# A change to a kernel

A Trainium2 kernel in raw Bass. Each change is traced through the code before it is run; then its result is given, and at the end why.

## The inputs

From the reference program:

~~~python
kernel_name = 'mk_recurrent_d1_jaxref_r4_34a3f0'
~~~

The reference program's inputs, by name, type and shape:

~~~text
L0_attn_x: float32 [4, 2048, 256]
L0_attn_Wq: float32 [256, 256]
L0_attn_bq: float32 [256]
L0_attn_Wk: float32 [256, 256]
L0_attn_bk: float32 [256]
L0_attn_Wv: float32 [256, 256]
L0_attn_bv: float32 [256]
L0_attn_gamma: float32 [1]
L0_ffn_w_gate: float32 [704, 256]
L0_ffn_w_up: float32 [704, 256]
L0_ffn_w_down: float32 [256, 704]
~~~

## The kernel

This version passes the check below. Parts that the changes do not touch are left out, as marked.

~~~python
from contextlib import ExitStack
import concourse.bass as bass
from concourse import mybir
from concourse.alu_op_type import AluOpType as ALU
ACT = mybir.ActivationFunctionType
AX = mybir.AxisListType
F32 = mybir.dt.float32
F16 = mybir.dt.float16
BF16 = mybir.dt.bfloat16
P = 128
D = 256
I = 704
# ... lines 13 to 17 left out
BLK = 16
XB = D // BLK
HB = I // BLK
CH = I // 2
CB = CH // BLK
KD = D // P
NCH = 2 * I // P
LOCH = NCH // 2
GUR = 2 * I // P
R0 = (GUR + 1) // 2
RING = 12
TRING = 14
# ... lines 30 to 34 left out
TIE = 1.0 + 2.0 ** -22
BIG = 2.0 ** 22
CUT = 1.5 * BIG
XSCALE = 256.0
WTOP = 1024.0
HTOP = 256.0
MTOP = 32768.0
def build(nc, x, Wq, bq, Wk, bk, Wv, bv, gamma, w_gate, w_up, w_down, out):
    xf = x.rearrange("b c d -> (b c) d").rearrange("(u p j) d -> u p (j d)", p=P, j=2)
    of = out.rearrange("b c d -> (b c) d").rearrange("(u p j) d -> u p (j d)", p=P, j=2)
    with ExitStack() as ctx:
        def sb(name, shape, dt=F32):
            return ctx.enter_context(nc.sbuf_tensor(name, shape, dt))
# ... lines 48 to 51 left out
        GU = ps("GU", [P, 2, 2, 512])
        TR = ps("TR", [P, 2, 1024], F16)
        DS = ps("DS", [P, 512])
        G = ps("G", [P, 512])
        id16 = sb("id16", [P, P], F16)
        id32 = sb("id32", [P, P])
        ones32 = sb("ones32", [P, P])
# ... lines 59 to 64 left out
        wqT = sb("wqT", [P, KD, D])
        wkT = sb("wkT", [P, KD, D])
# ... lines 67 to 74 left out
        wtop = sb("wtop", [2, 1])
        wdiag = sb("wdiag", [2, 2])
        wall = sb("wall", [P, 2])
        wbeta = sb("wbeta", [P, 2])
        wkap = sb("wkap", [P, 2])
        ws1 = sb("ws1", [P, 3 * 96], BF16)
        ws2 = sb("ws2", [P, 3 * 96], F16)
        xnat = sb("xnat", [P, RING, 2, 2 * D], F16)
# ... lines 83 to 97 left out
        xt = sb("xt", [P, 2, 2 * D])
# ... lines 99 to 103 left out
        h = sb("h", [P, 2, 2 * I])
# ... lines 105 to 112 left out
        hs2 = sb("hs2", [P, 2, 2 * HB], F16)
        ht = sb("ht", [P, 6 * D])
        hT = sb("hT", [P, 6 * D])
# ... lines 116 to 124 stand in the diff
        t1q, t1k, prod = HLs, As, wqkv
        tcol = sb("tcol", [P, 4])
# ... lines 127 to 133 stand in the diff
        gi = sb("gi", [P, 2])
        rt = sb("rt", [P, 2])
        mt = sb("mt", [P, 2, D + 1])
# ... lines 137 to 144 left out
        o = sb("o", [P, 2, 2 * D])
        xend = [xin[:, 0].rearrange("p j d -> p (j d)"), xin[:, 1].rearrange("p j d -> p (j d)"),
                xs[:, 0].rearrange("p j d -> p (j d)"), xs[:, 1].rearrange("p j d -> p (j d)"),
# ... lines 148 to 154 stand in the diff
        wn = xnat[:, RING - 9:RING, :, :].rearrange("p a b c -> p (a b c)")
        gun = [wn[:, q * GUR * D:(q + 1) * GUR * D] for q in range(2)]
        DN = I + 64
        dn = [[wn[:, 2 * GUR * D + (2 * q + n) * DN:2 * GUR * D + (2 * q + n + 1) * DN] for n in range(2)]
              for q in range(2)]
        names = """consts ones table w_in0 w_in1 w_in2 small_w x_in0 x_in1 stats aggr var_m var_e rstd nb_d xs_done xhi
            xlo xamax xss_d xrr_d xs1_d xs2_d xt_d xT_d xw_d xg_d xhiq xloq x_tr x_ev gu_d sil_d h_d ham_d
            hss_d hrr_d hmx_d hbe_d hbq_d hs1_d hs2_d hun_d ht_d hT_d hw_d hg_d hhiq hloq hA_tr hB_tr hA_ev
            hB_ev down_d g_d s_d y_d o_d xe_in0 xe_in1 xend_in out_d0 out_d1 wamax wmaxd wmax_tr wtopd walld wbet wkapd wssd wrrd
            ws1d ws2d wtd wTd wwd wgd whid wlod dupd w_tr w_ev wd_ev a_tr a_ev wvs_mm wvs_ev bpre gram_d
            gram_e1 gram_e2 sum_rd sum_ev lh_tr G_ev t1_mm t1_ev prod1 prod_d col_mm norm_mm tcol_d
            nrm1 nrm2 row_ev inv_d n_tr n_ev raw_mm raw_ev cs_mm cs_ev pm_mm den1 den2 den3 den4 gt_d gi_d rt_d
            tmp_d mt_d mtop_d top_mm kap1 kap_d unm_d m_tr r_tr mhi_d rhi_d mats""".split()
        S = {n: sem(n) for n in names}
        def wait(eng, name, value):
            if not (isinstance(value, int) and value <= 0):
                eng.wait_ge(S[name], value)
        def ring(t, u, n):
            if isinstance(u, int):
                return t[:, u % n]
            k = t[:, bass.ds(u % n, 1)]
            dims = "b c" if len(t.shape) == 4 else "b c d"
            return k.rearrange(f"p a {dims} -> p (a b) {dims[2:]}")
# ... lines 178 to 249 left out
        def w_units():
            out_ = []
            for r0, r1 in ((0, R0), (R0, GUR)):
                out_.append((wraw[:, r0 * D:r1 * D], [paired(gun[q][:, r0 * D:r1 * D]) for q in range(2)], (r1 - r0) * XB))
            off = [0, 64]
            both = [wn[:, 2 * GUR * D + 2 * q * DN:2 * GUR * D + 2 * (q + 1) * DN]
                    .rearrange("p (n i) -> p n i", n=2)[:, :, off[q]:off[q] + I] for q in range(2)]
            out_.append((draw, both, 4 * CB))
# ... lines 258 to 264 stand in the diff
                yield (wview[:, :, b0 // CB, b0 % CB * BLK:(b0 % CB + e - b0) * BLK],
# ... lines 266 to 273 stand in the diff
        def down_columns(n, c):
            if c < 6:
                return dn[0][n][:, c * P:(c + 1) * P]
            if c < NCH:
                return dn[0][n][:, c * P - I:(c + 1) * P - I]
            return dn[1][n][:, (c - NCH) * P:(c - NCH + 1) * P]
# ... lines 280 to 326 left out
        def _(pool):
            g = nc.gpsimd
            g.memset(id16[:, :], 0.0).then_inc(S["consts"], 1)
            g.memset(id32[:, :], 0.0).then_inc(S["consts"], 1)
# ... lines 331 to 337 left out
            def w_divide(z):
                src, _, blks = w_units()[z]
                pool.wait_ge(S["wrrd"], z + 1)
                if z == 2:
                    pool.wait_ge(S["wgd"], 1)
                g.tensor_tensor(paired_in_order(w_t[z][:, 0:blks * BLK]), in_order(src),
                                spread_in_order(wrr[:, 96 * z:96 * z + blks], blks), ALU.mult).then_inc(S["wtd"], 1)
            def x_rstd(p):
                u = p + LEADA
                wait(pool, "var_e", u + 1)
# ... lines 348 to 352 left out
            def x_low(p, k):
                u, q = p + LEADA, (k + LEADA) % 2
                wait(pool, "xhi", u + 1)
                slot = ring(xnat, u, RING)
                g.tensor_tensor(slot[:, :, D:2 * D], xs[:, q], slot[:, :, 0:D], ALU.subtract).then_inc(S["xlo"], 1)
            def x_divide(p, k):
                u, q = p + LEADA, (k + LEADA) % 2
                wait(pool, "xrr_d", u + 1)
                wait(pool, "xg_d", u - 1)
                g.tensor_tensor(paired_in_order(xt[:, q]), in_order(xs[:, q].rearrange("p j d -> p (j d)")),
# ... lines 363 to 376 stand in the diff
                    g.tensor_tensor(prod[:, z], t1[:, :, :], wT[:, :, :], ALU.mult).then_inc(S["prod1"], 1)
                    wait(pool, "prod1", 2 * b + z + 1)
                    g.tensor_tensor(prod[:, z, 0], prod[:, z, 0], prod[:, z, 1], ALU.add).then_inc(S["prod_d"], 1)
            def iteration(p, k, b=0, i=-1, tail=False, h_at=None):
                on = active(p, tail, h_at)
                if i == 3:
                    wait(pool, "gram_d", 2 * b + 2)
                if on["mb"]:
# ... lines 385 to 390 stand in the diff
                if on["o"]:
                    e, ko = p - LAGE - 1, (k + LAGE + 1) % 2
                    wait(pool, "y_d", 4 * e + 4)
                    if at_end(p):
                        pool.wait_ge(S["xend_in"], 16 * ENDS)
                        g.tensor_tensor(end_row(p), y[:, ko], end_row(p), ALU.add).then_inc(S["o_d"], 1)
                    else:
                        wait(pool, f"xe_in{ko}", 8 * (e - ko) + 16)
                        wait(pool, f"out_d{ko}", 8 * (e - ko) + 16)
                        g.tensor_tensor(o[:, ko], y[:, ko], xe[:, ko], ALU.add).then_inc(S["o_d"], 1)
# ... lines 401 to 417 left out
        def _(act):
            a = nc.scalar
            def w_abs(z):
                _, _, blks = w_units()[z]
                act.wait_ge(S["wtd"], z + 1)
                if z == 2:
                    act.wait_ge(S["wgd"], 1)
                a.activation(w_T[z][:, 0:blks * BLK], w_t[z][:, 0:blks * BLK], ACT.Abs, scale=BIG).then_inc(S["wTd"], 1)
            def gate_up_out(r):
                act.wait_ge(S["w_tr"], r + 1)
# ... lines 428 to 437 stand in the diff
                n = 4 * p + 2 * j + c
                wait(act, "gu_d", n + 1)
                wait(act, "h_d", n - 1)
                if isinstance(n, int) and n == 0:
                    act.wait_ge(S["wkapd"], 1)
                a.activation(sil[:, c], GU[:, c, 0, 0:CH], ACT.Silu, scale=wkap[:, 0:1]).then_inc(S["sil_d"], 1)
            def hidden_out(p, j):
# ... lines 445 to 447 left out
                a.copy(hqT[:, j, 0:6], TR[:, j, 0:6 * P].rearrange("p (c m) -> p c m", m=P)).then_inc(S["hA_ev"], 1)
                wait(act, "hB_tr", n + 1)
                a.copy(hqT[:, j, 6:NCH], TR[:, 1 - j, 0:5 * P].rearrange("p (c m) -> p c m", m=P)).then_inc(S["hB_ev"], 1)
            def xn_out(u, at, j, done):
                rows_ = ring(xnT, u, TRING)[:, j].rearrange("p (z m) t -> p z m t", m=KD)
                from_ = TR[:, j, 512:1024].rearrange("p (z m t) -> p z m t", z=2, m=KD)
                for m in range(KD):
                    last = a.activation(rows_[:, :, m], from_[:, :, m], ACT.Copy, accum_out=xsum[:, m, at + j:at + j + 1])
                last.then_inc(S[done], 1)
            def rows_out(p, k, j, n_on, e_on, b, i):
                q = (k + LEADT) % 2
                wait(act, "x_tr", 2 * (p + LEADT) + j + 1)
                wait(act, "gu_d", 4 * (p + LEADT - 1))
                last = a.copy(xqT[:, q, j], TR[:, j, 0:512].rearrange("p (c m) -> p c m", m=P))
                if not n_on:
                    last.then_inc(S["x_ev"], 1)
                    return
                if e_on:
                    wait(act, "s_d", 4 * (p - LAGE - 1) + 2 + 2 * j)
                if i == 1 and j == 0:
                    wait(act, "sum_ev", b + 1)
                xn_out(p + LEADN, (i + PB - 1) % PB * 2, j, "x_ev")
# ... lines 470 to 477 left out
            def x_abs(p, k):
                u, q = p + LEADB, (k + LEADB) % 2
                wait(act, "xt_d", u + 1)
                wait(act, "xg_d", u)
                a.activation(xT[:, :], xt[:, q], ACT.Abs, scale=BIG).then_inc(S["xT_d"], 1)
            def h_abs(p):
                wait(act, "ht_d", p)
                wait(act, "hg_d", p - 1)
                a.activation(hT[:, 0:2 * I], ht[:, 0:2 * I], ACT.Abs, scale=BIG).then_inc(S["hT_d"], 1)
            def x_stats(p):
                u = p + LEADA
                wait(act, "nb_d", u)
                wait(act, "aggr", 2 * u + 2)
                a.activation(nm[:, :], mv[:, :, 0], ACT.Copy, scale=-1.0).then_inc(S["var_m"], 1)
                a.activation(ve[:, :], mv[:, :, 1], ACT.Copy, bias=EPS_LN / XSCALE ** 2, scale=1.0 / XSCALE ** 2).then_inc(S["var_e"], 1)
            def x_high(p, k):
# ... lines 494 to 496 left out
                a.copy(xs1[:, q], xss[:, q]).then_inc(S["xs1_d"], 1)
            def h_high(p, k):
# ... lines 499 to 501 left out
                a.activation(hbq[:, :], hbe[:, :], ACT.Copy, scale=HTOP).then_inc(S["hbq_d"], 1)
                wait(act, "g_d", 2 * (u - 1))
                a.activation(hun[:, q], hmx[:, :], ACT.Copy, scale=wkap[:, 1:2]).then_inc(S["hun_d"], 1)
                wait(act, "hbq_d", u + 1)
                wait(act, "hhiq", 2 * (u - 1))
                for j in range(2):
                    own = slice(j * HB, (j + 1) * HB)
                    a.activation(hs1[:, q, own], hss[:, own], ACT.Copy, scale=hbq[:, j:j + 1]).then_inc(S["hs1_d"], 1)
            def x_norm(p, k):
                u, q = p + LEADA, (k + LEADA) % 2
                wait(act, "nb_d", u + 1)
                wait(act, "xlo", u - 1)
# ... lines 514 to 517 left out
                if isinstance(p, int) and p == 0:
                    act.wait_ge(S["w_tr"], GUR)
                if isinstance(p, int) and u == RING - 9 + 2 * GUR * D // (4 * D):
                    act.wait_ge(S["w_tr"], GUR + len(down_groups()))
                wait(act, "xs_done", u + 1)
                a.copy(ring(xnat, u, RING)[:, :, 0:D], xs[:, q]).then_inc(S["xhi"], 1)
            act.wait_ge(S["consts"], 3)
            a.activation(sil[:, 0, 0:4], half[:, :], ACT.Silu).then_inc(S["table"], 1)
            x_stats(-3)
            x_norm(-3, 1)
# ... lines 528 to 544 stand in the diff
                    a.copy(wdT[:, c0:c0 + nc_, n * P:(n + 1) * P],
                           TR[:, (i + j) % 2, 0:nc_ * P].rearrange("p (c m) -> p c m", m=P)).then_inc(S["w_ev"], 1)
            def iteration(p, k, b=0, i=-1, tail=False, h_at=None):
                on = active(p, tail, h_at)
# ... lines 549 to 558 stand in the diff
                if on["xb"]:
                    x_abs(p, k)
# ... lines 561 to 563 left out
                    h_high(p, k)
                if on["xf"]:
# ... lines 566 to 572 stand in the diff
                if on["m"]:
                    silu(p, 1, 0)
                down_out(p, 1)
                if on["h"]:
                    hidden_out(h_p, 1)
                if on["xa"]:
# ... lines 579 to 591 stand in the diff
            v = nc.vector
            v.memset(ones32[:, :], 1.0).then_inc(S["ones"], 1)
            v.memset(lift[:, :], 0.0).then_inc(S["bpre"], 1)
            v.memset(Rx[:, :], 0.0).then_inc(S["bpre"], 1)
            v.memset(wvx[:, :, D + 1:D + 2], 1.0).then_inc(S["bpre"], 1)
            for n in range(2):
                v.memset(dn[1][n][:, 0:64], 0.0).then_inc(S["dupd"], 1)
            dve.wait_ge(S["consts"], 4)
            v.tensor_copy(paired_in_order(perm16[:, :]), in_order(id16[:, :])).then_inc(S["ones"], 1)
            dve.wait_ge(S["bpre"], 3)
            v.memset(lift[0:1, :], XSCALE).then_inc(S["bpre"], 1)
            v.memset(lift[32:33, :], XSCALE).then_inc(S["bpre"], 1)
            def x_front(p, k):
                u, q = p + LEADA, (k + LEADA) % 2
                dve.wait_ge(S[f"x_in{q}"], 8 * (u - q) + 16)
                for j in range(2):
                    v.bn_stats(st[:, j], xin[:, q, j]).then_inc(S["stats"], 1)
            def x_var():
                for j in range(2):
                    v.bn_aggr(mv[:, j], st[:, j]).then_inc(S["aggr"], 1)
            def x_scales(p, k, part):
                u, q = p + LEADA, (k + LEADA) % 2
                if part == 0:
                    wait(dve, "xs_done", u + 1)
                    v.tensor_reduce(xam[:, :], xs[:, q].rearrange("p j (b k) -> p (j b) k", b=XB), AX.X, ALU.max, apply_absolute_value=True).then_inc(S["xamax"], 1)
                if part == 1:
                    wait(dve, "xamax", u + 1)
                    v.tensor_scalar(xss[:, q], xam[:, :], TIE / 6.0, 1e-12 * XSCALE, ALU.mult, ALU.max).then_inc(S["xss_d"], 1)
                if part == 2:
                    wait(dve, "xss_d", u + 1)
                    wait(dve, "xt_d", u)
                    v.reciprocal(xrr[:, :], xss[:, q]).then_inc(S["xrr_d"], 1)
                if part == 3:
                    wait(dve, "xs1_d", u + 1)
                    v.scalar_tensor_tensor(xs2[:, q], xss[:, q], 1.0, xs1[:, q], ALU.mult, ALU.subtract).then_inc(S["xs2_d"], 1)
            def x_round(p, k, part):
                u, q = p + LEADB, (k + LEADB) % 2
                if part == 0:
                    wait(dve, "xT_d", u + 1)
                    v.scalar_tensor_tensor(xt[:, q], xT[:, :], CUT, xt[:, q], ALU.max, ALU.subtract).then_inc(S["xw_d"], 1)
                if part == 1:
                    wait(dve, "xw_d", u + 1)
                    v.scalar_tensor_tensor(xg[:, :], xT[:, :], CUT, xt[:, q], ALU.max, ALU.subtract).then_inc(S["xg_d"], 1)
                if part == 2:
                    wait(dve, "xg_d", u + 1)
                    wait(dve, "xs2_d", u + 1)
                    wait(dve, "x_tr", 2 * (u - 1))
                    for part_, scales, done in ((1, xs1, "xhiq"), (0, xs2, "xloq")):
                        v.tensor_tensor(xq[:, q, :, part_], paired(xg[:, :]), spread(scales[:, q], 2 * XB),
                                        ALU.mult).then_inc(S[done], 1)
# ... lines 642 to 650 left out
            def h_scales(p, k, part):
                u, q = p, k
                if part == 0:
                    wait(dve, "h_d", 4 * u + 4)
                    v.tensor_reduce(per_block(ham[:, :]), paired_in_order(h[:, q]), AX.X, ALU.max,
                                    apply_absolute_value=True).then_inc(S["ham_d"], 1)
                if part == 1:
                    wait(dve, "ham_d", u + 1)
                    v.tensor_scalar(hss[:, :], ham[:, :], TIE / 6.0, 1e-12, ALU.mult, ALU.max).then_inc(S["hss_d"], 1)
                if part == 2:
                    wait(dve, "hss_d", u + 1)
                    v.reciprocal(hrr[:, q], hss[:, :]).then_inc(S["hrr_d"], 1)
            def h_parts(p, k, part):
                u, q = p - 1, (k + 1) % 2
                if part == 0:
                    wait(dve, "hun_d", u)
                    v.tensor_reduce(hmx[:, :], hss[:, :].rearrange("p (j b) -> p j b", j=2), AX.X, ALU.max).then_inc(S["hmx_d"], 1)
                if part == 1:
                    wait(dve, "hmx_d", u + 1)
                    wait(dve, "hbq_d", u)
                    v.reciprocal(hbe[:, :], hmx[:, :]).then_inc(S["hbe_d"], 1)
                if part == 2:
                    wait(dve, "hs1_d", 2 * u + 2)
                    for j in range(2):
                        own = slice(j * HB, (j + 1) * HB)
                        v.scalar_tensor_tensor(hs2[:, q, own], hss[:, own], hbq[:, j:j + 1], hs1[:, q, own],
                                               ALU.mult, ALU.subtract).then_inc(S["hs2_d"], 1)
# ... lines 678 to 712 left out
            def answer(b, step):
# ... lines 714 to 723 left out
                if step == "sums":
                    wait(dve, "x_ev", 2 * ((b + 1) * PB - 1))
                    v.tensor_reduce(ssum[:, :], xsum[:, :, :], AX.X, ALU.add).then_inc(S["sum_rd"], 1)
                    wait(dve, "sum_rd", b + 1)
                    v.tensor_scalar(scol[:, :], ssum[:, :], 1.0 / XSCALE, None, ALU.mult).then_inc(S["sum_ev"], 1)
                if step == "turn":
                    wait(dve, "lh_tr", b + 1)
                    v.tensor_tensor(Gs[:, :, :], G[:, :].rearrange("p (k n) -> p k n", k=KD), As[:, :, :], ALU.add).then_inc(S["G_ev"], 1)
# ... lines 732 to 739 left out
                if step == "cols":
                    wait(dve, "col_mm", b + 1)
                    v.tensor_tensor(tcol[:, :], G[:, 0:4], bcolc[:, :], ALU.add).then_inc(S["tcol_d"], 1)
                    v.tensor_tensor(tqrow[:, :], G[0:1, D:2 * D], cbq[:, :], ALU.add).then_inc(S["row_ev"], 1)
                    wait(dve, "tcol_d", b + 1)
                    v.tensor_tensor(nrm[:, :], tcol[:, :], bcol[:, :], ALU.mult).then_inc(S["nrm1"], 1)
                if step == "norms":
                    wait(dve, "norm_mm", b + 1)
                    wait(dve, "nrm1", b + 1)
                    v.tensor_tensor(nrm[:, :], G[:, 0:4], nrm[:, :], ALU.add).then_inc(S["nrm2"], 1)
# ... lines 750 to 756 left out
                if step == "tailor":
# ... lines 758 to 760 left out
                    v.tensor_copy(css[:, :], G[:, 0:4]).then_inc(S["cs_ev"], 1)
                    wait(dve, "cs_ev", b + 1)
                    v.scalar_tensor_tensor(den[:, :], tcol[:, 0:2], EPS_SUM, cs[:, :, 1], ALU.mult, ALU.add).then_inc(S["den1"], 1)
# ... lines 764 to 766 left out
                    v.tensor_scalar(den[:, :], den[:, :], float(D), None, ALU.add).then_inc(S["den3"], 1)
                    wait(dve, "den3", b + 1)
                    v.reciprocal(den[:, :], den[:, :]).then_inc(S["den4"], 1)
# ... lines 770 to 774 left out
                    for i in range(2):
                        v.scalar_tensor_tensor(mt[:, i, i * P:(i + 1) * P], wvs[:, i * P:(i + 1) * P], gt[:, i:i + 1], id32[:, :],
                                               ALU.mult, ALU.add).then_inc(S["tmp_d"], 1)
# ... lines 778 to 780 left out
                if step == "product":
# ... lines 782 to 785 left out
                    for i in range(2):
                        v.scalar_tensor_tensor(mt[:, i, 0:D], G[:, i * D:(i + 1) * D], gi[:, i:i + 1], mt[:, i, 0:D],
                                               ALU.mult, ALU.add).then_inc(S["mt_d"], 1)
                        v.scalar_tensor_tensor(mt[:, i, D:D + 1], cs[:, i, 0:1], gi[:, i:i + 1], rt[:, i:i + 1],
                                               ALU.mult, ALU.add).then_inc(S["mt_d"], 1)
                    wait(dve, "mt_d", 4 * b + 4)
                    v.tensor_reduce(mtop[:, :], mt[:, :, :], AX.XY, ALU.max, apply_absolute_value=True).then_inc(S["mtop_d"], 1)
                if step == "top":
                    wait(dve, "top_mm", b + 1)
                    v.tensor_copy(ktop[:, :], G[:, 0:1]).then_inc(S["kap1"], 1)
                    v.reciprocal(kap[:, :], G[:, 0:1]).then_inc(S["kap1"], 1)
                    wait(dve, "kap1", 2 * b + 2)
                    v.tensor_scalar(kap[:, :], kap[:, :], MTOP, None, ALU.mult).then_inc(S["kap_d"], 1)
                if step in ("high_low", "high_low_row"):
                    v.tensor_scalar(unm[:, :], ktop[:, :], 1.0 / (MTOP * XSCALE), None, ALU.mult).then_inc(S["unm_d"], 1)
                    wait(dve, "kap_d", b + 1)
                    wait(dve, "m_tr", b + 1)
                    gm = G[:, :].rearrange("p (k n) -> p k n", k=KD)
                    v.tensor_scalar(Mx[:, 0], gm, kap[:, 0:1], None, ALU.mult).then_inc(S["mhi_d"], 1)
                    wait(dve, "mhi_d", b + 1)
                    v.scalar_tensor_tensor(Mx[:, 1], gm, kap[:, 0:1], Mx[:, 0], ALU.mult, ALU.subtract).then_inc(S["mats"], 1)
                if step in ("row", "high_low_row"):
                    wait(dve, "r_tr", b + 1)
                    v.tensor_scalar(Rx[0:1, :], G[0:1, 0:D], kap[0:1, 0:1], None, ALU.mult).then_inc(S["rhi_d"], 1)
# ... lines 810 to 862 stand in the diff
                dve.wait_ge(S["ws2d"], z + 1)
                for part, scales, done in ((0, ws1, "whid"), (1, ws2, "wlod")):
                    v.tensor_tensor(dst[part], paired(w_g[z][:, 0:blks * BLK]),
                                    spread(scales[:, 96 * z:96 * z + blks], blks), ALU.mult).then_inc(S[done], 1)
# ... lines 867 to 912 stand in the diff
                    step = at_step(ANSWERS, ANSWERS_END, b, (i, j, c))
                    if step in ("high_low", "high_low_row"):
# ... lines 915 to 928 left out
                if on["xf"]:
                    wait(dve, "stats", 2 * (p + LEADA + 1) + 2)
                    wait(dve, "var_e", p + LEADA + 1)
                if on["mb"]:
                    h_parts(p, k, 0)
                if on["xf"]:
                    x_var()
                if on["mb"]:
                    h_parts(p, k, 1)
                attention(0, 1)
                if on["m"]:
# ... lines 940 to 945 stand in the diff
                if on["xb"]:
                    x_round(p, k, 0)
                if on["mb"]:
                    h_parts(p, k, 2)
                if on["xb"]:
                    x_round(p, k, 1)
                if on["xa"]:
                    x_scales(p, k, 1)
                if on["xb"]:
                    x_scales(p - 1, 1 - k, 3)
                if on["mb"]:
                    h_round(p, k, 0)
                if on["xa"]:
                    x_scales(p, k, 2)
                if on["m"]:
# ... lines 961 to 966 stand in the diff
                    h_round(p, k, 1)
                attention(1, 0)
                if on["mb"]:
                    h_round(p, k, 2)
                if on["m"]:
# ... lines 972 to 977 stand in the diff
                if on["m"]:
                    h_scales(p, k, 0)
# ... lines 980 to 987 left out
        def _(pe):
            t = nc.tensor
            pe.wait_ge(S["consts"], 5)
# ... lines 991 to 1034 stand in the diff
            def hidden_transposes(p, k, j, c, x_on):
                u, q = p - LAGH, k
                n = 2 * u + j
# ... lines 1038 to 1041 left out
                if (j, c) == (0, 0):
                    if isinstance(u, int) and u == 0:
# ... lines 1044 to 1058 left out
                for z in (range(6) if c == 0 else range(6, NCH)):
                    zz = z if c == 0 else z - 6
                    last = t.transpose(TR[:, bank, zz * P:(zz + 1) * P], hq[:, q, j, z * P:(z + 1) * P], id16[:, :])
                last.then_inc(S["hA_tr" if c == 0 else "hB_tr"], 1)
            def row_transposes(p, k, j, h_on, n_on):
                u, q = p + LEADT, (k + LEADT) % 2
                if j == 0:
                    wait(pe, "xhiq", u + 1)
                    wait(pe, "xloq", u + 1)
                wait(pe, "x_ev", 2 * u - 1 + j)
# ... lines 1069 to 1077 stand in the diff
                    last = t.transpose(TR[:, j, z * P:(z + 1) * P], xq[:, q, j, z // 2, z % 2 * P:(z % 2 + 1) * P], id16[:, :])
                if n_on:
                    wait(pe, "xlo", p + LEADN + 1)
# ... lines 1081 to 1091 stand in the diff
                    wait(pe, "x_ev", 2 * p + 1 + j)
                wait(pe, "h_d", n - 1)
                if s_on:
# ... lines 1095 to 1098 left out
                for z, (a_, b_) in enumerate(terms):
                    for kc in range(KD):
                        for m in range(2):
                            last = t.matmul(GU[:, c, m, 0:CH], xqT[:, k, j, 2 * a_ + kc], wgu[:, b_, kc, 2 * m + c],
# ... lines 1103 to 1114 left out
            def s_terms(bank, e, j, columns, inc):
                slot = ring(xnT, e, TRING)
# ... lines 1117 to 1142 left out
            def ask(b, step):
                tiles = TOKENS // P
                if step in ("gram0_first", "gram0_last", "gram1"):
# ... lines 1146 to 1148 left out
                    wait(pe, "xlo", b * PB + n1 // 2)
                    wait(pe, "xhi", b * PB + n1 // 2)
# ... lines 1151 to 1215 left out
                if step == "top":
                    wait(pe, "mtop_d", b + 1)
                    t.matmul(G[:, 0:1], ones32[:, :], mtop[:, :], start=True, stop=True).then_inc(S["top_mm"], 1)
# ... lines 1219 to 1229 left out
            def iteration(p, k, b=0, i=-1, tail=False, h_at=None):
# ... lines 1231 to 1236 left out
                for j in range(2):
# ... lines 1238 to 1243 left out
                    if on["h"]:
                        hidden_transposes(h_p, k, j, 0, on["xt"])
                        hidden_transposes(h_p, k, j, 1, on["xt"])
# ... lines 1247 to 1251 left out
                    if on["xt"]:
                        row_transposes(p, k, j, on["h"], on["xn"])
                    attention(j, 1)
                    if on["h"]:
                        down_product(h_p, k, j)
# ... lines 1257 to 1266 stand in the diff
_OUT = (4, 2048, 256)
def kernel(**inputs):
# ... lines 1269 to 1281 left out
~~~

## The check

Each version is built for the chip and then run in the instruction-level simulator with its race detector on. The run must end, and the outputs must be finite and agree with the reference within bounds. A version can fail by a data race, a semaphore race, a deadlock, NaN or inf, wrong values, a read of memory that it has not written, or a refusal by the build. The simulator fills memory that was never written with NaN and refuses most reads of bytes that still belong to an earlier tile.

## Change 1, to the kernel above

~~~diff
--- before.py
+++ after.py
@@ -116,9 +116,8 @@
         hg = sb("hg", [P, 6 * D], F16)
         hq = sb("hq", [P, 2, 2, 2 * I], F16)
         hqT = sb("hqT", [P, 2, NCH, P], F16)
-        HLs = sb("HLs", [P, KD, D])
-        As = sb("As", [P, KD, D])
-        Gs = sb("Gs", [P, KD, D])
+        algebra = sb("algebra", [P, 4, KD, D])
+        HLs, As, Gs, raw = (algebra[:, z] for z in range(4))
         xsum = sb("xsum", [P, 2, 2 * PB])
         ssum = sb("ssum", [P, 2])
         scol = sb("scol", [P, 2])
@@ -127,7 +126,6 @@
         nrm = sb("nrm", [P, 4])
         inv = sb("inv", [P, 4])
         tqrow = sb("tqrow", [1, D])
-        raw = sb("raw", [P, KD, D])
         css = sb("css", [P, 4])
         den = sb("den", [P, 2])
         gt = sb("gt", [P, 2])
@@ -148,7 +146,7 @@
                 xt[:, 0], xt[:, 1], xT[:, :]]
         wam, wss, wrr = (y[:, :, :].rearrange("p a b -> p (a b)")[:, i * 288:(i + 1) * 288] for i in range(3))
         wraw = gring[:, :, :, :].rearrange("p a b c -> p (a b c)")[:, 0:GUR * D]
-        draw = h[:, 0, :]
+        draw = algebra[:, :, :, :].rearrange("p a b c -> p (a b c)")[:, 0:2 * I]
         spare = gring[:, :, :, :].rearrange("p a b c -> p (a b c)")[:, GUR * D:2 * GRING * D]
         w_t, w_T, w_g = ((a, b_, a) for a, b_ in ((ht, h[:, 1, :]), (hT, spare),
                                                   (hg, hqT[:, :, :, :].rearrange("p a b c -> p (a b c)"))))
@@ -258,7 +256,7 @@
             return out_
         def gate_up_copies(r):
             wview = wgu[:, :, :, :, :].rearrange("p q k m n -> p (q k) m n")
-            tv = GU[:, r % 2, 0, :].rearrange("p (c n) -> p c n", c=4)
+            tv = GU[:, r % 2, r // 2 % 2, :].rearrange("p (c n) -> p c n", c=4)
             b0, b1 = 8 * r, 8 * r + 8
             while b0 < b1:
                 e = min(b1, (b0 // CB + 1) * CB)
@@ -266,8 +264,8 @@
                        tv[:, :, (b0 - 8 * r) * BLK:(e - 8 * r) * BLK])
                 b0 = e
         def down_slots(p, j):
-            n = 2 * p + j if isinstance(p, int) else -1
-            return list(enumerate(down_groups()))[2 * n:2 * n + 2] if 0 <= n < len(down_groups()) // 2 else []
+            half_ = len(down_groups()) // 2
+            return list(enumerate(down_groups()))[j * half_:(j + 1) * half_] if isinstance(p, int) and p == 1 else []
         def down_groups():
             total = NCH + LOCH + 1
             return [(n, c0, min(8, total - c0)) for n in range(2) for c0 in range(0, total, 8)]
@@ -363,14 +361,14 @@
                                 spread_in_order(xrr[:, :], 2 * XB), ALU.mult).then_inc(S["xt_d"], 1)
             x_rstd(-3)
             w_divide(0)
-            x_low(-3, 1)
             w_divide(1)
             x_divide(-3, 1)
+            x_low(-3, 1)
             x_rstd(-2)
-            w_divide(2)
             x_low(-2, 0)
             x_divide(-2, 0)
             x_rstd(-1)
+            w_divide(2)
             def norm_products(b):
                 for z, (t1, wT) in enumerate(((t1q, wqT), (t1k, wkT))):
                     wait(pool, "t1_ev", 2 * b + 2)
@@ -385,6 +383,8 @@
                     u, q = p - 1, (k + 1) % 2
                     wait(pool, "hrr_d", u + 1)
                     wait(pool, "hg_d", u)
+                    if isinstance(p, int) and u == 0:
+                        pool.wait_ge(S["wgd"], 3)
                     g.tensor_tensor(paired(ht[:, 0:2 * I]), paired(h[:, q]), spread(hrr[:, q], 4 * CB),
                                     ALU.mult).then_inc(S["ht_d"], 1)
                 last_batch = isinstance(b, int) and b == BATCHES - 1
@@ -428,10 +428,10 @@
                 for dst, src in gate_up_copies(r):
                     last = a.copy(dst, src)
                 last.then_inc(S["w_ev"], 1)
-            def attention_weights_out():
-                for i, dst in enumerate((wqT, wkT)):
-                    act.wait_ge(S["a_tr"], i + 1)
-                    a.copy(dst[:, :, :], G[:, :].rearrange("p (k n) -> p k n", k=KD)).then_inc(S["a_ev"], 1)
+            def attention_weights_out(i):
+                act.wait_ge(S["a_tr"], i + 1)
+                a.copy((wqT, wkT)[i][:, :, :], G[:, :].rearrange("p (k n) -> p k n", k=KD)).then_inc(S["a_ev"], 1)
+            def value_sums_out():
                 act.wait_ge(S["wvs_mm"], 1)
                 a.copy(wvs[:, :], G[:, 0:D + 2]).then_inc(S["wvs_ev"], 1)
             def silu(p, j, c):
@@ -528,17 +528,20 @@
             w_abs(0)
             x_high(-3, 1)
             w_abs(1)
+            x_abs(-2, 0)
+            attention_weights_out(0)
             x_stats(-2)
-            x_abs(-2, 0)
-            attention_weights_out()
-            w_abs(2)
+            attention_weights_out(1)
             x_norm(-2, 0)
-            for r in range(0, GUR, 2):
+            value_sums_out()
+            for j in range(2):
+                act.wait_ge(S["n_tr"], j + 1)
+                xn_out(0, 0, j, "n_ev")
+            for r in range(GUR):
                 gate_up_out(r)
-                if r == 2:
+                if r == R0 - 1:
                     x_high(-2, 0)
-                if r == 8:
-                    x_stats(-1)
+            x_stats(-1)
             def down_out(p, j):
                 for i, (n, c0, nc_) in down_slots(p, j):
                     act.wait_ge(S["w_tr"], GUR + i + 1)
@@ -549,10 +552,15 @@
                 h_p = p if h_at is None else h_at
                 if i == 3:
                     wait(act, "gram_d", 2 * b + 2)
+                if on["xt"] and not on["m"]:
+                    for j in range(2):
+                        rows_out(p, k, j, on["xn"], on["e"], b, i)
                 if on["xa"]:
                     x_norm(p, k)
                 if on["m"]:
                     silu(p, 0, 0)
+                if isinstance(p, int) and p == 0:
+                    w_abs(2)
                 down_out(p, 0)
                 if on["h"]:
                     hidden_out(h_p, 0)
@@ -566,7 +574,7 @@
                     x_stats(p + 1)
                 if on["mb"]:
                     h_abs(p)
-                if on["xt"]:
+                if on["xt"] and on["m"]:
                     rows_out(p, k, 0, on["xn"], on["e"], b, i)
                 if on["h"]:
                     g_out(h_p, k, 0, on["e"])
@@ -579,13 +587,10 @@
                     x_high(p, k)
                 if on["m"]:
                     silu(p, 1, 1)
-                if on["xt"]:
+                if on["xt"] and on["m"]:
                     rows_out(p, k, 1, on["xn"], on["e"], b, i)
                 if on["h"]:
                     g_out(h_p, k, 1, on["e"])
-            for j in range(2):
-                act.wait_ge(S["n_tr"], j + 1)
-                xn_out(0, 0, j, "n_ev")
             drive(act, iteration)
         @block.vector
         def _(dve):
@@ -810,53 +815,55 @@
                     wait(dve, "rhi_d", b + 1)
                     v.scalar_tensor_tensor(Rx[32:33, :], G[0:1, 0:D], kap[0:1, 0:1], Rx[0:1, :], ALU.mult,
                                            ALU.subtract).then_inc(S["mats"], 1)
-            def w_scales(z):
+            def w_scales(z, part):
                 src, _, blks = w_units()[z]
                 own = slice(96 * z, 96 * z + blks)
-                dve.wait_ge(S[f"w_in{z}"], 48 if z == 0 else 16)
-                v.tensor_reduce(wam[:, own], src.rearrange("p (b k) -> p b k", k=BLK),
-                                AX.X, ALU.max, apply_absolute_value=True).then_inc(S["wamax"], 1)
-                dve.wait_ge(S["wamax"], z + 1)
-                v.tensor_scalar(wss[:, own], wam[:, own], TIE / 6.0, 1e-12, ALU.mult, ALU.max).then_inc(S["wssd"], 1)
-                dve.wait_ge(S["wssd"], z + 1)
-                v.reciprocal(wrr[:, own], wss[:, own]).then_inc(S["wrrd"], 1)
+                if part == 0:
+                    dve.wait_ge(S[f"w_in{z}"], 48 if z == 0 else 16)
+                    v.tensor_reduce(wam[:, own], src.rearrange("p (b k) -> p b k", k=BLK),
+                                    AX.X, ALU.max, apply_absolute_value=True).then_inc(S["wamax"], 1)
+                if part == 1:
+                    dve.wait_ge(S["wamax"], z + 1)
+                    v.tensor_scalar(wss[:, own], wam[:, own], TIE / 6.0, 1e-12, ALU.mult, ALU.max).then_inc(S["wssd"], 1)
+                if part == 2:
+                    dve.wait_ge(S["wssd"], z + 1)
+                    v.reciprocal(wrr[:, own], wss[:, own]).then_inc(S["wrrd"], 1)
             def w_largest():
                 for m, own in enumerate((slice(0, GUR * XB), slice(192, 192 + 4 * CB))):
                     v.tensor_reduce(wmax[:, m:m + 1], wam[:, own], AX.X, ALU.max).then_inc(S["wmaxd"], 1)
-            def w_parts():
-                dve.wait_ge(S["wmax_tr"], 1)
-                v.tensor_reduce(wtop[:, :], DS[0:2, 0:P], AX.X, ALU.max).then_inc(S["wtopd"], 1)
-                dve.wait_ge(S["wtopd"], 1)
-                v.tensor_scalar(wdiag[:, :], id32[0:2, 0:2], wtop[:, 0:1], None, ALU.mult).then_inc(S["wtopd"], 1)
-                dve.wait_ge(S["walld"], 1)
-                v.tensor_scalar(wbeta[:, :], DS[:, 0:2], 6e-12, 1.0 / WTOP, ALU.max, ALU.mult).then_inc(S["wbet"], 1)
-                dve.wait_ge(S["wbet"], 1)
-                v.tensor_scalar(wkap[:, 0:1], wbeta[:, 0:1], 1.0 / (XSCALE * TIE * TIE), None, ALU.mult).then_inc(S["wkapd"], 1)
-                v.tensor_scalar(wkap[:, 1:2], wbeta[:, 1:2], 1.0 / (HTOP * TIE * TIE), None, ALU.mult).then_inc(S["bpre"], 1)
-                v.reciprocal(wall[:, :], wbeta[:, :]).then_inc(S["wbet"], 1)
-                dve.wait_ge(S["wbet"], 2)
-                for z in range(3):
-                    n = (R0 * XB, (GUR - R0) * XB, 4 * CB)[z]
-                    own = slice(96 * z, 96 * z + n)
-                    v.tensor_scalar(wss[:, own], wss[:, own], wall[:, z // 2:z // 2 + 1], -1.0, ALU.mult, ALU.mult).then_inc(S["wssd"], 1)
-                    dve.wait_ge(S["wssd"], z + 4)
-                    v.tensor_copy(ws1[:, own], wss[:, own]).then_inc(S["ws1d"], 1)
-                    dve.wait_ge(S["ws1d"], z + 1)
-                    v.tensor_tensor(ws2[:, own], wss[:, own], ws1[:, own], ALU.subtract).then_inc(S["ws2d"], 1)
-            def w_round(z):
+            def w_top(part):
+                if part == 0:
+                    dve.wait_ge(S["wmax_tr"], 1)
+                    v.tensor_reduce(wtop[:, :], DS[0:2, 0:P], AX.X, ALU.max).then_inc(S["wtopd"], 1)
+                    dve.wait_ge(S["wtopd"], 1)
+                    v.tensor_scalar(wdiag[:, :], id32[0:2, 0:2], wtop[:, 0:1], None, ALU.mult).then_inc(S["wtopd"], 1)
+                if part == 1:
+                    dve.wait_ge(S["walld"], 1)
+                    v.tensor_scalar(wbeta[:, :], DS[:, 0:2], 6e-12, 1.0 / WTOP, ALU.max, ALU.mult).then_inc(S["wbet"], 1)
+                    dve.wait_ge(S["wbet"], 1)
+                    v.tensor_scalar(wkap[:, 0:1], wbeta[:, 0:1], 1.0 / (XSCALE * TIE * TIE), None, ALU.mult).then_inc(S["wkapd"], 1)
+                    v.tensor_scalar(wkap[:, 1:2], wbeta[:, 1:2], 1.0 / (HTOP * TIE * TIE), None, ALU.mult).then_inc(S["bpre"], 1)
+                    v.reciprocal(wall[:, :], wbeta[:, :]).then_inc(S["wbet"], 1)
+                    dve.wait_ge(S["wbet"], 2)
+            def w_parts(z):
+                n = (R0 * XB, (GUR - R0) * XB, 4 * CB)[z]
+                own = slice(96 * z, 96 * z + n)
+                v.tensor_scalar(wss[:, own], wss[:, own], wall[:, z // 2:z // 2 + 1], -1.0, ALU.mult, ALU.mult).then_inc(S["wssd"], 1)
+                dve.wait_ge(S["wssd"], z + 4)
+                v.tensor_copy(ws1[:, own], wss[:, own]).then_inc(S["ws1d"], 1)
+                dve.wait_ge(S["ws1d"], z + 1)
+                v.tensor_tensor(ws2[:, own], wss[:, own], ws1[:, own], ALU.subtract).then_inc(S["ws2d"], 1)
+            def w_round(z, part):
                 _, _, blks = w_units()[z]
                 n = blks * BLK
-                dve.wait_ge(S["wTd"], z + 1)
-                v.scalar_tensor_tensor(w_t[z][:, 0:n], w_T[z][:, 0:n], CUT, w_t[z][:, 0:n], ALU.max, ALU.add).then_inc(S["wwd"], 1)
-                dve.wait_ge(S["wwd"], z + 1)
-                if z == 2:
-                    dve.wait_ge(S["wlod"], 1)
-                v.scalar_tensor_tensor(w_g[z][:, 0:n], w_T[z][:, 0:n], CUT, w_t[z][:, 0:n], ALU.max, ALU.subtract).then_inc(S["wgd"], 1)
-            def gate_up_out(r):
-                dve.wait_ge(S["w_tr"], r + 1)
-                for dst, src in gate_up_copies(r):
-                    last = v.tensor_copy(dst, src)
-                last.then_inc(S["wd_ev"], 1)
+                if part == 0:
+                    dve.wait_ge(S["wTd"], z + 1)
+                    v.scalar_tensor_tensor(w_t[z][:, 0:n], w_T[z][:, 0:n], CUT, w_t[z][:, 0:n], ALU.max, ALU.add).then_inc(S["wwd"], 1)
+                if part == 1:
+                    dve.wait_ge(S["wwd"], z + 1)
+                    if z == 2:
+                        dve.wait_ge(S["wlod"], 1)
+                    v.scalar_tensor_tensor(w_g[z][:, 0:n], w_T[z][:, 0:n], CUT, w_t[z][:, 0:n], ALU.max, ALU.subtract).then_inc(S["wgd"], 1)
             def w_scaled(z):
                 _, dst, blks = w_units()[z]
                 dve.wait_ge(S["wgd"], z + 1)
@@ -867,46 +874,57 @@
             x_front(-3, 1)
             dve.wait_ge(S["stats"], 2)
             x_var()
-            w_scales(0)
-            w_scales(1)
             for part in range(3):
-                x_scales(-3, 1, part)
-            w_scales(2)
+                w_scales(0, part)
+            w_scales(1, 0)
+            x_scales(-3, 1, 0)
+            w_scales(1, 1)
+            x_scales(-3, 1, 1)
+            w_scales(1, 2)
+            x_scales(-3, 1, 2)
+            w_scales(2, 0)
             w_largest()
-            x_scales(-3, 1, 3)
             x_front(-2, 0)
             dve.wait_ge(S["stats"], 4)
             dve.wait_ge(S["var_e"], 1)
+            x_var()
+            w_top(0)
+            w_round(0, 0)
+            w_scales(2, 1)
+            w_top(1)
+            w_scales(2, 2)
+            w_round(0, 1)
+            w_parts(0)
+            w_scaled(0)
+            x_scales(-3, 1, 3)
+            w_round(1, 0)
+            x_scales(-2, 0, 0)
+            w_round(1, 1)
+            x_scales(-2, 0, 1)
+            x_scales(-2, 0, 2)
+            w_parts(1)
+            w_scaled(1)
+            for part in range(3):
+                x_round(-2, 0, part)
+            w_parts(2)
+            x_front(-1, 1)
+            dve.wait_ge(S["stats"], 6)
+            dve.wait_ge(S["var_e"], 2)
             x_var()
             dve.wait_ge(S["small_w"], 16 * (4 + 3 * KD))
             dve.wait_ge(S["out_d0"], 16)
             dve.wait_ge(S["out_d1"], 16)
             v.tensor_scalar(bcolc[:, :], bcol[:, :], float(TOKENS), None, ALU.mult).then_inc(S["bpre"], 1)
             v.tensor_scalar(cbq[:, :], bbc[0:1, 0], float(TOKENS), None, ALU.mult).then_inc(S["bpre"], 1)
-            w_round(0)
-            w_round(1)
-            w_parts()
-            w_scaled(0)
-            w_scaled(1)
-            gate_up_out(1)
-            for part in range(3):
-                x_scales(-2, 0, part)
-            gate_up_out(3)
-            for part in range(3):
-                x_round(-2, 0, part)
-            gate_up_out(5)
-            x_front(-1, 1)
-            dve.wait_ge(S["stats"], 6)
-            dve.wait_ge(S["var_e"], 2)
-            x_var()
-            gate_up_out(7)
-            gate_up_out(9)
-            w_round(2)
-            w_scaled(2)
-            dve.wait_ge(S["whid"], 3)
-            for n in range(2):
-                v.tensor_copy(dn[0][n][:, I:DN], dn[0][n][:, 0:64]).then_inc(S["dupd"], 1)
             dve.wait_ge(S["bpre"], 8)
+            def down_weights(part):
+                if part < 2:
+                    w_round(2, part)
+                    return
+                w_scaled(2)
+                dve.wait_ge(S["whid"], 3)
+                for n in range(2):
+                    v.tensor_copy(dn[0][n][:, I:DN], dn[0][n][:, 0:64]).then_inc(S["dupd"], 1)
             def iteration(p, k, b=0, i=-1, tail=False, h_at=None):
                 on = active(p, tail, h_at)
                 def attention(j, c):
@@ -940,6 +958,8 @@
                     h_mul(p, k, 0, 1, i)
                 if s_beside(p, 0, tail) and not last_halves(0, i):
                     e_half(p, k, 0, 1)
+                if isinstance(p, int) and p == 0:
+                    down_weights(0)
                 if on["e"] and not on["m"]:
                     e_mul(p, k, 0)
                 attention(0, 2)
@@ -961,6 +981,8 @@
                     h_mul(p, k, 1, 0, i)
                 if s_beside(p, 1, tail):
                     e_half(p, k, 1, 0)
+                if isinstance(p, int) and p == 0:
+                    down_weights(1)
                 if on["xb"]:
                     x_round(p, k, 2)
                 if on["mb"]:
@@ -972,6 +994,8 @@
                     h_mul(p, k, 1, 1, i)
                 if s_beside(p, 1, tail):
                     e_half(p, k, 1, 1)
+                if isinstance(p, int) and p == 0:
+                    down_weights(2)
                 attention(1, 1)
                 if on["mb"]:
                     h_round(p, k, 3)
@@ -991,44 +1015,55 @@
             pe.wait_ge(S["ones"], 2)
             pe.wait_ge(S["wmaxd"], 2)
             t.transpose(DS[0:2, 0:P], wmax[:, :], id32[:, :]).then_inc(S["wmax_tr"], 1)
-            pe.wait_ge(S["wtopd"], 2)
-            t.matmul(DS[:, 0:2], ones32[0:2, :], wdiag[:, :], start=True, stop=True).then_inc(S["walld"], 1)
             pe.wait_ge(S["small_w"], 16 * (4 + 3 * KD))
             pe.wait_ge(S["out_d1"], 16)
             pe.wait_ge(S["bpre"], 3)
-            for i in range(2):
+            def attention_weights(i):
                 if i:
                     pe.wait_ge(S["a_ev"], i)
                 for k in range(KD):
                     for n in range(KD):
                         last = t.transpose(G[:, k * D + n * P:k * D + (n + 1) * P], wqkv[:, i, n, k * P:(k + 1) * P], id32[:, :])
                 last.then_inc(S["a_tr"], 1)
+            def norm_transposes(u, j):
+                slot = ring(xnat, u, RING)
+                for z in range(4):
+                    last = t.transpose(TR[:, j, (4 + z) * P:(5 + z) * P], slot[:, j, z * P:(z + 1) * P], id16[:, :])
+                return last
+            attention_weights(0)
+            pe.wait_ge(S["wtopd"], 2)
+            t.matmul(DS[:, 0:2], ones32[0:2, :], wdiag[:, :], start=True, stop=True).then_inc(S["walld"], 1)
+            attention_weights(1)
             pe.wait_ge(S["a_ev"], 2)
             for m in range(KD):
                 last = t.matmul(G[:, 0:D + 2], ones32[:, :], wvx[:, m], start=(m == 0), stop=(m == KD - 1))
             last.then_inc(S["wvs_mm"], 1)
+            for j in range(2):
+                pe.wait_ge(S["xhi"], 1)
+                pe.wait_ge(S["xlo"], 1)
+                norm_transposes(0, j).then_inc(S["n_tr"], 1)
             for r in range(GUR):
                 pe.wait_ge(S["whid"], 1 if r < R0 else 2)
                 pe.wait_ge(S["wlod"], 1 if r < R0 else 2)
-                if r >= 2:
-                    pe.wait_ge(S["wd_ev" if r % 2 else "w_ev"], r // 2)
+                if r >= 4:
+                    pe.wait_ge(S["w_ev"], r - 3)
                 for q in range(2):
                     for c in range(KD):
                         z = q * KD + c
-                        last = t.matmul(GU[:, r % 2, 0, z * P:(z + 1) * P], gun[q][:, r * D + c * P:r * D + (c + 1) * P],
+                        last = t.matmul(GU[:, r % 2, r // 2 % 2, z * P:(z + 1) * P], gun[q][:, r * D + c * P:r * D + (c + 1) * P],
                                         perm16[:, :], start=True, stop=True)
                 last.then_inc(S["w_tr"], 1)
             pe.wait_ge(S["bpre"], 8)
             pe.wait_ge(S["wvs_ev"], 1)
-            pe.wait_ge(S["w_ev"], (GUR + 1) // 2)
-            pe.wait_ge(S["wd_ev"], GUR // 2)
+            pe.wait_ge(S["w_ev"], GUR)
             def down_transposes(p, j):
                 for i, (n, c0, nc_) in down_slots(p, j):
                     pe.wait_ge(S["whid"], 3)
                     pe.wait_ge(S["wlod"], 3)
                     pe.wait_ge(S["dupd"], 4)
                     pe.wait_ge(S["x_ev"], 2 * (p + LEADT) + j)
-                    pe.wait_ge(S["w_ev"], (GUR + 1) // 2 + i - i % 2)
+                    if i % 3:
+                        pe.wait_ge(S["w_ev"], GUR + i - 1)
                     for c in range(nc_):
                         last = t.transpose(TR[:, (i + j) % 2, c * P:(c + 1) * P], down_columns(n, c0 + c), id16[:, :])
                     last.then_inc(S["w_tr"], 1)
@@ -1069,9 +1104,7 @@
                 if h_on:
                     wait(pe, "hA_ev", 2 * (p - LAGH) + 1 + j)
                 if down_slots(p, j):
-                    wait(pe, "w_ev", (GUR + 1) // 2 + 2 * (2 * p + j + 1))
-                if isinstance(p, int) and p == 1 and j == 1:
-                    wait(pe, "w_ev", (GUR + 1) // 2 + len(down_groups()))
+                    wait(pe, "w_ev", GUR + (j + 1) * len(down_groups()) // 2)
                 if isinstance(p, int) and p == -1:
                     pe.wait_ge(S["n_ev"], 2)
                 for z in range(4):
@@ -1081,11 +1114,6 @@
                     wait(pe, "xhi", p + LEADN + 1)
                     last = norm_transposes(p + LEADN, j)
                 last.then_inc(S["x_tr"], 1)
-            def norm_transposes(u, j):
-                slot = ring(xnat, u, RING)
-                for z in range(4):
-                    last = t.transpose(TR[:, j, (4 + z) * P:(5 + z) * P], slot[:, j, z * P:(z + 1) * P], id16[:, :])
-                return last
             def gate_up(p, k, j, c, s_on, b, i):
                 n = 4 * p + 2 * j + c
                 if c == 0:
@@ -1257,10 +1285,6 @@
                     if on["e"] and not on["m"]:
                         s_product(p, k, j, b, i == 6 and j == 0)
                     attention(j, 2)
-            for j in range(2):
-                pe.wait_ge(S["xhi"], 1)
-                pe.wait_ge(S["xlo"], 1)
-                norm_transposes(0, j).then_inc(S["n_tr"], 1)
             drive(pe, iteration)
 _INS = ["L0_attn_x", "L0_attn_Wq", "L0_attn_bq", "L0_attn_Wk", "L0_attn_bk", "L0_attn_Wv", "L0_attn_bv",
         "L0_attn_gamma", "L0_ffn_w_gate", "L0_ffn_w_up", "L0_ffn_w_down"]
~~~

### Trace

1. The diff, in order.
- SBUF: `HLs, As, Gs, raw` become slices of `algebra` [P,4,2,256].
- `draw` moves from `h[:, 0, :]` to the first 1408 words of `algebra`.
- `gate_up_copies` uses GU bank (r%2, r//2%2).
- `down_slots`: six groups, all at p=1, three per j.
- Pool prologue: `x_low(-3)` and `w_divide(2)` move later; new wait on `wgd` 3 at u=0.
- ACT: `attention_weights_out(i)` is split, `value_sums_out` added, the `n_tr` copies move earlier, all eleven `gate_up_out` run on ACT, `w_abs(2)` runs at p=0, and `rows_out` comes first where m is off.
- DVE: `w_scales`, `w_parts`, `w_round` are split and interleaved; `w_top` and `down_weights` are new; `gate_up_out` is gone.
- PE: `attention_weights`, earlier norm transposes, four GU banks, `w_ev` counts based on GUR.

2. `algebra`: 4·512·4 = 8 KiB replaces four 2 KiB tensors, so space is unchanged. `draw` covers HLs, As and 384 words of Gs. Does algebra work overwrite it early? The last reader is `w_divide(2)`, giving `wtd` 3, which ACT awaits in `w_abs(2)`, giving `wTd` 3, which DVE awaits in `w_round(2, 0)` at p=0. Gram answers need a batch of tiles, with DVE already past that wait. Closed by `dve.wait_ge(S["wTd"], z + 1)`. The loading DMA's line is left out.

3. GU: r=0..3 use banks (0,0),(1,0),(0,1),(1,1); r=4 returns to (0,0) and waits `w_ev` ≥ 1, so copy 0 is out. r=10 uses (0,1), last used by r=6, and waits 7. The copies index the same bank. ACT raises `w_ev` to 11 and PE waits `w_ev` GUR before the iterations. The removed `wd_ev` waits went with their only increments. Closed.

4. Down groups: total = 11+5+1 = 17, so c0 = 0, 8, 16 for two n, six groups. At p=1, j=0: i=0,1,2 on TR banks 0,1,0; i=2 waits `w_ev` 12, group 0 copied. At j=1: i=3,4,5 on banks 0,1,0. i=3 has no `w_ev` wait, but `row_transposes(1,0)` waited GUR+3 = 14, and `x_ev` ≥ 2u+1 covers its row copy. i=4 waits 14, i=5 waits 15, group 3 copied. Row j=1 waits 17, which replaces the removed full wait. ACT indexes the same `(i + j) % 2`. Closed.

5. Buffers of z=2 are ht, hT, hg, shared with z=0. `w_divide(2)` waits `wgd` 1 before ht; `w_abs(2)` waits `wgd` 1 before hT; `w_round(2,1)` waits `wlod` 1 before hg. At p=1 pool rewrites ht only after the new `wgd` 3; `h_abs` then waits `ht_d` 1 before hT. hg is next written by DVE itself, after `w_scaled(2)`. dn lies in slots 8.5 to 11.5 of xnat, while p=0 fills slot u=3. Closed.

6. Deadlock in the prologue? PE: wmax transpose (`wmaxd` 2), `attention_weights(0)` needing no ACT copy, then `wtopd` 2 for the DS matmul. DVE's `w_top(0)` waits only `wmax_tr` 1; `w_top(1)` waits `walld`. ACT reaches `attention_weights_out(0)` after `x_abs(-2,0)`, needing `xt_d` 1 from pool's `x_divide(-3)`, which needs `xrr_d` 1, early on DVE. `x_scales(-2,0,0)` needs `xs_done` 2 from `x_norm(-2)`, before the gate/up loop. ACT's r=0..5 need `whid` 1, already issued by then; r≥6 need `whid` 2, for which DVE needs only earlier ACT work. `x_high(-2)` at r=5 precedes DVE's need of `xs1_d` 2. Pool: `x_rstd(-1)` needs `var_e` 3 from `x_stats(-1)`, then `w_divide(2)` needs `wrrd` 3 and `wgd` 1. No cycle in the printed lines.

7. p=-1 and p=0. Prologue norm tile 0 and `x_ev` 2·(PB-1) for a batch put LEADN at 2, so PE at p=-1 needs `xhi` and `xlo` 2, both from the prologue; putting `rows_out` before `x_norm(-1)` is harmless. At p=0 ACT issues `silu(0,0,0)` then `w_abs(2)`; DVE's `down_weights(0)` stands after its first two halves and needs only `wTd` 3. No cycle.

8. DVE read-after-write with the split functions. The moved waits on `wamax` and `wssd` are listed. `w_scales(0, ...)` keeps all three parts in order. `w_scales(1, 1)` waits `wamax` 2 and `w_scales(1, 2)` waits `wssd` 2. `w_scales(2, 2)` waits `wssd` 3 before `w_parts(0)` adds the fourth; then `w_parts` waits 4, 5, 6. `ws2d` and `wgd` counts agree.
One place remains: the order is now `w_scales(2, 0)`, `w_largest()`, and `w_scales(2, 1)` much later. `w_scales(2, 0)` ends with the reduce into `wam[:, own]`, columns 192 to 280, incrementing `wamax` to 3. `w_largest` has no wait: its m=1 reduce reads `wam[:, own]` with `slice(192, 192 + 4 * CB)`, the same columns 192 to 280.

9. Does anything order that read? The last `wamax` wait before it is value 2, from `w_scales(1, 1)`; it covers the m=0 read of 0 to 176 only. Wait 3 now stands in `w_scales(2, 1)`, after `w_largest`. Before the change `w_scales(2)` waited `wamax` 3 inside itself, ahead of `w_largest`.
Does same-engine order suffice? The Trainium skill's VectorE page states that the DRAIN does not make a same-engine read-after-write safe, and that a semaphore is one remedy; an intervening DVE op removed staleness in its measurement. The m=0 reduce does intervene, so the value may well come out right, but no semaphore orders the pair. The kernel itself keeps a semaphore in that shape: in "cols", `tcol` is written, the `tqrow` op intervenes, and `dve.wait_ge`-style `wait(dve, "tcol_d", b + 1)` still precedes the read. The suspicion stays open as an unordered access.

10. Others: the PE reads of `wmax` wait `wmaxd` 2; G is reused only after `a_ev` 1 and 2, and its later use after `wvs_ev`; TR norm halves are followed by `n_ev` 2 at p=-1. These close.

11. Weighing: buffers, banks and counts hold, and no cycle appears. The fault is the m=1 reduce of `w_largest` reading `wam` columns 192 to 280 with no wait on `wamax` 3, present on every schedule because both instructions are adjacent in one stream. The forecast is a data race on `wam`; the remaining chance is that the detector accepts the DVE order with one op between.

Verdict before the run: it fails with a data race (chance of passing: 17 in 100).

### Result

The version failed with a data race.

~~~text
RaceCondition: Single-core race (core 0)
READ(y) without proper synchronization with prior op WRITE(y) which is DVE instruction #23, but this READ is only synchronized with DVE instructions through #20.
Prior Instruction I-3473 : DVE TensorReduce wait:S[w_in2]>=16 out=[dt.float32@y_set+192:[[1024, 128], [1, 88]]] in=[dt.float32@algebra_set:[[2048, 128], [16, 88], [1, 16]]] op=AluOpType.max axis=AxisListType.X apply_absolute_value=True  update:S[wamax]++1
Current Instruction I-3475 : DVE TensorReduce out=[dt.float32@wmax_set+1:[[2, 128], [1, 1]]] in=[dt.float32@y_set+192:[[1024, 128], [1, 88]]] op=AluOpType.max axis=AxisListType.X  update:S[wmaxd]++1
~~~

## Trying a fix

Steps 8 and 9 found this fault. I-3473 is the reduce of `w_scales(2, 0)`, raising `wamax` to 3; I-3475 is the m=1 reduce of `w_largest`, reading the same 88 columns from `y_set+192`. A repair can supply the wait for 3 before that read.

~~~diff
--- before.py
+++ after.py
@@ -830,4 +830,5 @@
                     v.reciprocal(wrr[:, own], wss[:, own]).then_inc(S["wrrd"], 1)
             def w_largest():
+                dve.wait_ge(S["wamax"], 3)
                 for m, own in enumerate((slice(0, GUR * XB), slice(192, 192 + 4 * CB))):
                     v.tensor_reduce(wmax[:, m:m + 1], wam[:, own], AX.X, ALU.max).then_inc(S["wmaxd"], 1)
~~~

The wait stands after all three increments of `wamax` in the same DVE stream, each from a reduce that needs only its loaded weights, so it cannot deadlock. It covers both reads of `wam`, and the later wait in `w_scales(2, 1)` stays valid. No count or space changes. The remaining risk is a second fault that the first one hid, most likely in the moved work of p=0 and p=1 or in the left-out lines. Chance of passing: 75 in 100.

The patched version passed the check.

The pass confirms that the missing wait was the only fault this check finds in the printed schedule; the patched version was not run on a chip. The patch cures it. Placed at the head of `w_largest`, the wait also holds the m=0 reduce, whose columns come from the first two units; the code before the change held it in the same way, since `w_scales(2)` waited for 3 ahead of `w_largest()`. The wait in `w_scales(2, 1)` is now redundant.

## Why change 1 failed

Under this check, a read needs a wait or an explicit drain that covers the write even when both run on DVE; the message shows this pair, which had neither, refused. Before the change, `w_scales` waited for `wamax` at `z + 1` in its own body, so the wait for 3 preceded `w_largest()`. The split moved it to part 1, which now comes after.

On a chip (not run), the Trainium skill's VectorE page warns that DRAIN does not protect such a read, but says one intervening DVE op removes the staleness. The m=0 reduce intervenes, so likely only the checker objects, though that measurement covers other instruction pairs.

The trace in hindsight. Steps 8 and 9 decided it, and they hold.

Step 6 is false in "waits only `wmax_tr` 1": `w_top(0)` also waits `wtopd` 1, met by its own first reduce, so no cycle follows. Step 11 is false in "both instructions are adjacent in one stream": the m=0 reduce stands between them, as step 9 itself said.

Step 7's LEADN of 2 and step 5's claim on hg rest on left-out lines. The result settles step 9's doubt: the detector does not accept one DVE op between.

To carry over. When a function is split into parts and interleaved, list the waits each part carries and check that every reader placed between the parts, such as `w_largest()` here, still has a wait covering its producer on the same engine.
